# A change to a kernel

A Trainium2 kernel in raw Bass. Each change is traced through the code before it is run; then its result is given, and at the end why.

## The inputs

From the reference program:

~~~python
kernel_name = 'mk_adj_preln_d2_adj_r2_e12f38'
~~~

The reference program's inputs, by name, type and shape:

~~~text
x: float32 [10000, 128]
adj: float32 [10000, 10000]
L0_gnn_item_feat: float32 [10000, 128]
L0_gnn_W_item: float32 [128, 128]
L0_gnn_b_item: float32 [128]
L0_gnn_W_user: float32 [128, 128]
L0_gnn_b_user: float32 [128]
L1_gnn_gcn_w: float32 [128, 128]
L1_gnn_gcn_b: float32 [128]
L1_gnn_ln_g: float32 [128]
L1_gnn_ln_b: float32 [128]
L1_gnn_w_in: float32 [128, 512]
L1_gnn_conv_w: float32 [256, 4]
L1_gnn_conv_b: float32 [256]
L1_gnn_w_xp: float32 [256, 40]
L1_gnn_w_dt: float32 [8, 256]
L1_gnn_b_dt: float32 [256]
L1_gnn_A_log: float32 [256, 16]
L1_gnn_D_skip: float32 [256]
L1_gnn_w_out: float32 [256, 128]
~~~

## The kernel

This version passes the check below. Parts that the changes do not touch are left out, as marked.

~~~python
from contextlib import ExitStack
import concourse.bass as bass
from concourse import mybir
ALU = mybir.AluOpType
ACT = mybir.ActivationFunctionType
F32 = mybir.dt.float32
BF16 = mybir.dt.bfloat16
F32R = mybir.dt.float32r
CONSTS = 7
P = 128
D = 128
NODES = 10000
CW = 512
NC = -(-NODES // CW)
LASTW = NODES - (NC - 1) * CW
FULL = NODES // P
REST = NODES - FULL * P
GT = 3
NG = FULL // GT
RING = 5
FEAT_LOADS = 4
SPLIT = 6
STEPS = 16
NS = 16
DI = 256
HALF = DI // P
RANK = 8
TAPS = 4
EPS = 1e-5
FRONT_ACT = ["h", "square", "lnvar", "rstd", "norm", "norm_hi", "xc0", "xc1", "tap0", "tap1", "z0", "z1",
             "xabs", "xexp", "xln", "xsig", "dt_signed", "bc_hi", "bc_mid",
             "raw0", "abs0", "raw1", "abs1", "dexp", "dln", "zabs", "zexp", "zln", "zsig"]
FRONT_DVE = ["centre", "scaled", "norm_lo", "conv0", "conv1", "conv2", "conv3", "conv4", "conv5", "xmin",
             "dt_pair", "bc_rest", "bc_low", "one_e", "dt", "zmin"]
FRONT_POOL = ["u", "lost", "log", "dtu", "gate"]
FRONT_PE = ["gcn", "mean", "var", "xc0", "xc1", "z0", "z1", "dbc", "dt0", "dt1"]
class Count:
    def __init__(self, i, a, b):
        self.i, self.a, self.b = i, a, b
    def __add__(self, n):
        return Count(self.i, self.a, self.b + n)
    def __sub__(self, n):
        return Count(self.i, self.a, self.b - n)
    def __mul__(self, n):
        return Count(self.i, self.a * n, self.b * n)
def val(c):
    if isinstance(c, Count):
        assert c.b > 0, "a wait that isn't above zero in the first turn"
        return c.i * c.a + c.b if c.b else c.i * c.a
    return c
def act_at(c, name):
    return c * len(FRONT_ACT) + FRONT_ACT.index(name) + 1
def dve_at(c, name):
    return c * len(FRONT_DVE) + FRONT_DVE.index(name) + 1
def pool_at(c, name):
    return c * len(FRONT_POOL) + FRONT_POOL.index(name) + 1
def pe_at(c, name):
    return c * len(FRONT_PE) + FRONT_PE.index(name) + 1
def known(c, least):
    return c is not None and (not isinstance(c, int) or c >= least)
def row_tiles(w):
    return [(r, min(P, w - r * P)) for r in range(-(-w // P))]
def row_parts(w):
    whole, rest = divmod(w, P)
    return [(P, 0, whole)] + ([(rest, whole, whole + 1)] if rest else [])
def gnn_mamba(nc, adj_main, adj_last, adj_rest, x, featT, w_itemT, b_item, w_userT, b_user,
              gcn_w, gcn_b, ln_g, ln_b, w_in, conv_w, conv_b, w_xp, w_dt4, dt_rule, b_dt, A_log, D_skip, w_out, out):
    with ExitStack() as ctx:
        sbuf_start = nc.sbuf_base
        def sem(name):
            return ctx.enter_context(nc.semaphore(name))
        x1_dram = nc.dram_tensor("x1_dram", (NODES, D), F32, kind="Internal").ap()
        ctx.enter_context(nc.sbuf_tensor("all_sbuf", [P, (nc.sbuf_usable_end - nc.sbuf_base) // 4 - 32], F32))
        top = {"both": -(-sbuf_start // 32) * 32}
        def place(where, name, shape, dt=F32):
            size = 2 if dt == BF16 else 4
            for n in shape[1:]:
                size *= n
            t = nc.alloc_sbuf_tensor_at(name, shape, dt, offset=top[where])
            top[where] += -(-size // 32) * 32
            assert top[where] <= nc.sbuf_usable_end, (name, top[where] - nc.sbuf_usable_end)
            return t
        def both(name, shape, dt=F32):
            return place("both", name, shape, dt)
        adjb = both("adjb", [P, RING + 1, GT, CW])
        adjr = both("adjr", [REST, 2, CW])
        node_h = both("node_h", [P, (FULL + 1) * D])
        ident = both("ident", [P, P])
        mean_w = both("mean_w", [P, P])
        gcn_w_s = both("gcn_w_s", [P, D])
        w_in_hi = both("w_in_hi", [P, 2 * DI], F32R)
        w_in_lo = both("w_in_lo", [P, 2 * DI], F32R)
# ... lines 93 to 119 left out
        def rows4(name):
            return place("layer0", name, [P, CW])
# ... lines 122 to 125 left out
        aggT = agg_w[:, :]
        item_raw = [agg_w, x1_w]
        w_in_raw = user_w
        small_raw = userT
        w_itemT_s = place("layer0", "w_itemT_s", [P, D])
        w_userT_s = place("layer0", "w_userT_s", [P, D])
        bias_b = place("layer0", "bias_b", [P, 2, D])
        def pair(name):
            return place("layer1", name, [P, HALF, CW])
        pick = place("layer1", "pick", [P, 2 * NS, P], BF16)
        u = [pair(f"u{k}") for k in range(2)]
        dt = [pair(f"dt{k}") for k in range(2)]
        dtu = [pair(f"dtu{k}") for k in range(2)]
        gate = [pair(f"gate{k}") for k in range(2)]
        ta, tb, gh = pair("ta"), pair("tb"), pair("gh")
        g_s, h_s = gh[:, 0, :], gh[:, 1, :]
        norm_hi = place("layer1", "norm_hi", [P, CW], F32R)
        norm_lo = place("layer1", "norm_lo", [P, CW], F32R)
        parts = [place("layer1", f"parts{k}", [P, CW], BF16) for k in range(2)]
        rest_s = place("layer1", "rest_s", [P, CW])
        dt_pair = place("layer1", "dt_pair", [4 * RANK, CW], F32R)
        x1_in = place("layer1", "x1_in", [P, CW])[:, :].rearrange("p (r d) -> p r d", d=D)
        xc = place("layer1", "xc", [P, HALF, CW + TAPS - 1])
        decay = [pair(f"decay{k}") for k in range(2)]
        drive = [pair(f"drive{k}") for k in range(4)]
        hist = [pair(f"hist{k}") for k in range(2)]
        ysum = [pair(f"ysum{k}") for k in range(2)]
        def bank(name):
            return ctx.enter_context(nc.psum_tensor(name, [P, CW], F32))
        acc = [bank(f"acc{i}") for i in range(2)]
# ... lines 156 to 165 left out
        item_kept = sem("item_kept")
        item_split = sem("item_split")
        slot_in = [sem(f"adj_in{i}") for i in range(RING + 1)]
        rest_in = sem("rest_in")
        group_used = sem("group_used")
        tile_used = sem("tile_used")
        adj_hi_ready = sem("adj_hi_ready")
        adj_split = sem("adj_split")
        item_hi_ready = sem("item_hi_ready")
        item_rest_ready = sem("item_rest_ready")
        w_in_raw_in = sem("w_in_raw_in")
        weights_hi = sem("weights_hi")
        weights_lo = sem("weights_lo")
        pick_cleared = sem("pick_cleared")
        pick_ready = sem("pick_ready")
        acc_full = sem("acc_full")
        acc_read = sem("acc_read")
        x_loaded = sem("x_loaded")
        user_bn = sem("user_bn")
# ... lines 185 to 199 left out
        node_ready = sem("node_ready")
# ... lines 201 to 203 left out
        front_act = sem("front_act")
        front_dve = sem("front_dve")
# ... lines 206 to 224 left out
        def width(c):
            return LASTW if isinstance(c, int) and c == NC - 1 else CW
        def slot_of(g):
            return (g % RING, g // RING) if g < NG - 1 else (RING, 0)
        TURNS = [(NG - 1) // RING] * RING + [1]
        def rounds(fori, one_round):
            def at(f):
                one_round(*[k if 0 <= k < NC else None for k in (f + 1, f, f - 1, f - 2)], f % 2)
            for f in range(-1, 4):
                at(f)
            with fori(0, (NC - 6) // 2) as i:
                for k in range(2):
                    one_round(Count(i, 2, 5 + k), Count(i, 2, 4 + k), Count(i, 2, 3 + k), Count(i, 2, 2 + k), k)
            for f in range(NC - 2, NC + 2):
                at(f)
        def chunks0(fori, one_chunk):
            for c in range(3):
                one_chunk(c, c % 2)
            with fori(0, (NC - 4) // 2) as i:
                one_chunk(Count(i, 2, 3), 1)
                one_chunk(Count(i, 2, 4), 0)
            one_chunk(NC - 1, (NC - 1) % 2)
        item_banks = b_all + c_all
        def items_at(g, all_so_far):
            return [k for k in range(NC) if (4 * k // GT <= g if all_so_far else 4 * k // GT == g)]
        def scan_index(s, f, n):
            return (s, n) if n < NS else (f, n - NS)
        def settled(engine):
            engine.wait_ge(consts, CONSTS)
        @block.sync
        def _(sp):
            def load_feat(k):
                cut = NC // FEAT_LOADS * 4 * P
                e = min((k + 1) * cut, NODES)
                sp.dma_start(node_h[:, k * cut:e], featT[:, k * cut:e]).then_inc(feat_in[k], 16)
            sp.dma_start(w_itemT_s[:, :], w_itemT).then_inc(weights_in, 16)
            load_feat(0)
            sp.dma_start(small_raw[0:1, DI:DI + D], b_item.rearrange("(a n) -> a n", a=1)).then_inc(weights_in, 16)
            sp.dma_start(small_raw[0:1, DI + D:DI + 2 * D], b_user.rearrange("(a n) -> a n", a=1)).then_inc(weights_in, 16)
            sp.dma_start(w_userT_s[:, :], w_userT).then_inc(weights_in, 16)
            sp.dma_start(small_raw[0:4 * RANK, 0:DI], w_dt4).then_inc(weights_in, 16)
            sp.dma_start(dt_rule_c[:, :], dt_rule).then_inc(weights_in, 16)
            sp.dma_start(w_in_raw[:, :], w_in).then_inc(w_in_raw_in, 16)
# ... lines 268 to 305 left out
            def chunk0(c, par):
                for g in range(NG):
                    if not known(c, 1) and g in (1, 6, 13):
                        load_feat((0, 1, 6, 13).index(g))
                    load_adj(0, c, g, par)
                    if g == 18 and known(c, 1):
                        store_x1(c - 1)
                    if g == 0:
                        load_x(c, par)
# ... lines 315 to 343 left out
            def store_out(t, par):
                sp.wait_ge(out_ready, val(t + 1))
                w = width(t)
                if w == CW:
                    sp.dma_start(out[bass.ds(val(t * CW), CW), :].rearrange("(r p) d -> p r d", p=P), x1_in
                                 ).then_inc(out_stored, 16)
                else:
                    whole = w // P * P
                    sp.dma_start(out[t * CW:t * CW + whole, :].rearrange("(r p) d -> p r d", p=P),
                                 x1_in[:, 0:w // P, :]).then_inc(out_stored, 16)
                    sp.dma_start(out[t * CW + whole:NODES, :], x1_in[0:w - whole, w // P, :]
                                 ).then_inc(out_stored, 16)
            def one_round(a, f, s, t, par):
                for g in range(NG):
                    if a is not None:
                        load_adj(1, a, g, 1 - par)
                    if t is not None and g == 2:
                        load_x1(t, par)
                    if t is not None and g == 18:
                        store_out(t, par)
                    if f is None and s is None and t is None and g == 16:
                        store_x1(NC - 1)
                        sp.wait_ge(x1_stored, (NC + 1) * 16)
# ... lines 367 to 369 left out
        def _(pool):
# ... lines 371 to 379 left out
            for k in range(NC):
                n_ = min(4, FULL - 4 * k)
                at_ = slice(4 * k * D, (4 * k + n_) * D)
                pool.wait_ge(item_hi_ready, k + 1)
                nc.gpsimd.tensor_tensor(item_lo[:, at_], item_raw[k % 2][:, 0:n_ * D], item_hi[:, at_].bitcast(F32),
                                        ALU.subtract).then_inc(item_split, 1)
            ld = [(gcn_w_s[:, :], gcn_w),
                  (w_out_s[:, :, :], w_out.rearrange("(h p) d -> p h d", p=P)),
# ... lines 388 to 398 left out
            for dst, src in ld:
                pool.dma_start(dst, src).then_inc(weights1_in, 16)
            def add_up(s, n, par):
                if s is None or n == 0:
                    return
                pool.wait_ge(weighed, val(s * NS + (n + 1)))
                if n > 1:
                    pool.wait_ge(summed, val(s * (NS - 1) + (n - 1)))
                w = width(s)
                y = ysum[par][:, :, 0:w]
                nc.gpsimd.tensor_tensor(y, y, drive[n % 4][:, :, 0:w], ALU.add).then_inc(summed, 1)
            def one_round(a, f, s, t, par):
                if f is None and s is None and t is None:
                    pool.wait_ge(acc_full, NC)
                    nc.gpsimd.memset(pick[:, :, :], 0.0).then_inc(pick_cleared, 1)
                    for k in range(3):
                        pool.wait_ge(pick_cleared, k + 1)
                        nc.gpsimd.affine_select(out=pick[:, :, :], in_=pick[:, :, :], compare_op=ALU.not_equal,
                                                fill=1.0, base=-32 * (k + 1), pattern=[[-1, 2 * NS], [0, P]],
                                                channel_multiplier=1).then_inc(pick_cleared if k < 2 else pick_ready, 1)
                for n in range(STEPS):
                    if n == 0:
                        add_up(t, NS - 1, par)
                    elif f is None or n not in (8, 12, 14):
                        add_up(s, n - 1, 1 - par)
                    if t is not None and n == 3:
                        pool.wait_ge(skip_added, val(t * 2 + 2))
                        pool.wait_ge(front_pool, val(pool_at(t, "gate")))
                        w = width(t)
                        y = ysum[par][:, :, 0:w]
                        nc.gpsimd.tensor_tensor(y, y, gate[par][:, :, 0:w], ALU.mult).then_inc(gated, 1)
                    if f is None:
                        continue
                    w = width(f)
                    if n == 8:
                        pool.wait_ge(front_act, val(act_at(f, "xsig")))
                        nc.gpsimd.tensor_tensor(u[par][:, :, 0:w], u[par][:, :, 0:w], ta[:, :, 0:w],
                                                ALU.mult).then_inc(front_pool, 1)
                        add_up(s, n - 1, 1 - par)
                    if n == 12:
                        pool.wait_ge(front_dve, val(dve_at(f, "one_e")))
                        pool.wait_ge(front_act, val(act_at(f, "dln")))
                        nc.gpsimd.tensor_tensor(gh[:, :, 0:w], ta[:, :, 0:w], gh[:, :, 0:w],
                                                ALU.subtract).then_inc(front_pool, 1)
                        pool.wait_ge(front_pool, val(pool_at(f, "lost")))
                        nc.gpsimd.tensor_tensor(tb[:, :, 0:w], tb[:, :, 0:w], gh[:, :, 0:w],
                                                ALU.add).then_inc(front_pool, 1)
                        add_up(s, n - 1, 1 - par)
                    if n == 14:
                        pool.wait_ge(front_dve, val(dve_at(f, "dt")))
                        if known(f, 2):
                            pool.wait_ge(drive_ready, val((f - 1) * NS))
                        nc.gpsimd.tensor_tensor(dtu[par][:, :, 0:w], dt[par][:, :, 0:w], u[par][:, :, 0:w],
                                                ALU.mult).then_inc(front_pool, 1)
                        add_up(s, n - 1, 1 - par)
                    if n == 15:
                        pool.wait_ge(front_act, val(act_at(f, "zsig")))
                        nc.gpsimd.tensor_tensor(gate[par][:, :, 0:w], gate[par][:, :, 0:w], ta[:, :, 0:w],
                                                ALU.mult).then_inc(front_pool, 1)
            rounds(pool.Fori, one_round)
        @block.scalar
        def _(act):
# ... lines 461 to 468 left out
            def item_part1(k):
                n_ = min(4, FULL - 4 * k)
                act.wait_ge(item_kept, k + 1)
                nc.scalar.activation(item_hi[:, 4 * k * D:(4 * k + n_) * D], item_raw[k % 2][:, 0:n_ * D],
                                     ACT.Copy).then_inc(item_hi_ready, 1)
            def take_lnv(k, w, stat, count):
                act.wait_ge(stat, val(count))
                for rows, a, b in row_parts(w):
                    ins = nc.scalar.activation(lnv[0:rows, k, a:b], moments[0:rows, k, a:b, 1], ACT.Ln,
                                               bias=eps_c[0:rows, :])
                return ins
            def take_rstd(k, w, lnv_done, count):
                act.wait_ge(lnv_done, val(count))
                for rows, a, b in row_parts(w):
                    ins = nc.scalar.activation(rstd4[0:rows, k, a:b], lnv[0:rows, k, a:b], ACT.Exp, scale=-0.5)
                return ins
            def normed(k, w, src, shift_done, count, write):
                act.wait_ge(shift_done, val(count))
                for r, rows in row_tiles(w):
                    ins = nc.scalar.activation(write(r, rows), src[0:rows, r, :], ACT.Relu,
                                               bias=nmr4[0:rows, k, r:r + 1], scale=rstd4[0:rows, k, r:r + 1])
                return ins
            def keep_acc(c, cc, par, dst):
                w = width(c)
                act.wait_ge(acc_full, val(cc + 1))
                return nc.scalar.activation(dst[:, 0:w], acc[par][:, 0:w], ACT.Copy)
            def node_rows(c):
                node = node_h[:, :].rearrange("p (t d) -> p t d", d=D)
                if isinstance(c, int):
                    write = lambda r, rows: node[0:rows, c * 4 + r, :]
                else:
                    write = lambda r, rows: node_h[0:rows, bass.ds(val(c * CW + r * D), D)]
                normed(1, width(c), x1_s, x1_shift, c + 1, write).then_inc(node_ready, 1)
            def split_hi(c, g, w):
                slot, turn = slot_of(g)
                act.wait_ge(slot_in[slot], val((c * TURNS[slot] + turn + 1) * 16))
                for j in range(GT):
                    t = g * GT + j
                    if t >= SPLIT or known(c, 1):
                        act.wait_ge(tile_used, val(c * FULL + t - SPLIT + 1))
                    nc.scalar.activation(adj_hi[:, t % SPLIT, 0:w], adjb[:, slot, j, 0:w], ACT.Copy
                                         ).then_inc(adj_hi_ready, 1)
            def chunk0(c, par):
                w = width(c)
                for g in range(NG):
# ... lines 514 to 534 left out
                    if g == 17:
                        if known(c, 1):
                            act.wait_ge(rows_done, val(c))
                        act.wait_ge(userT_done, val(c + 1))
                        nc.scalar.activation(userT[:, 0:w], misc[1][:, 0:w], ACT.Copy).then_inc(userT_kept, 1)
                    if known(c, 1) and g == 19:
                        node_rows(c - 1)
# ... lines 542 to 546 left out
            def decays(c, m, par):
                if c is None:
                    return
                if m == 0:
                    act.wait_ge(front_dve, val(dve_at(c, "dt")))
                if m >= 2 or known(c, 1):
                    act.wait_ge(scanned, val(c * NS + (m - 1)))
                w = width(c)
                for h in range(HALF):
                    ins = nc.scalar.activation(decay[m % 2][:, h, 0:w], dt[par][:, h, 0:w], ACT.Exp,
                                               scale=Aneg_c[:, h, m:m + 1])
                ins.then_inc(decay_ready, 1)
            def keep_state(c, m):
                if c is None:
                    return
                act.wait_ge(scanned, val(c * NS + (m + 1)))
                w = width(c)
                nc.scalar.activation(state[:, m, :], hist[m % 2][:, :, w - 1], ACT.Copy).then_inc(state_kept, 1)
            def one_round(a, f, s, t, par):
                if f is None and s is None and t is None:
                    act.wait_ge(rows_done, NC - 1)
                    keep_acc(NC - 1, NC - 1, (NC - 1) % 2, aggT).then_inc(acc_read, 1)
                    take_lnv(1, LASTW, x1_stat, NC).then_inc(x1_lnv, 1)
                    take_rstd(1, LASTW, x1_lnv, NC).then_inc(x1_rstd, 1)
                    node_rows(NC - 1)
                    return
                for n in range(STEPS):
                    c, m = scan_index(s, f, n + 1)
                    if n + 1 < NS:
                        decays(c, m, 1 - par)
                    c, m = (t, NS - 1) if n == 0 else (s, n - 1)
                    keep_state(c, m)
                    if f is None:
                        continue
                    w = width(f)
                    if n == 0:
                        if known(f, 1):
# ... lines 584 to 589 left out
                    if n == 2:
                        act.wait_ge(front_dve, val(dve_at(f, "centre")))
                        nc.scalar.activation(g_s[:, 0:w], h_s[:, 0:w], ACT.Square).then_inc(front_act, 1)
                    if n == 3:
# ... lines 594 to 598 left out
                    if n == 4:
                        act.wait_ge(front_dve, val(dve_at(f, "scaled")))
                        nc.scalar.activation(h_s[:, 0:w], h_s[:, 0:w], ACT.Identity, bias=ln_b_c[:, :],
                                             scale=ln_g_c[:, :]).then_inc(front_act, 1)
                        act.wait_ge(front_act, val(act_at(f, "norm")))
                        nc.scalar.activation(norm_hi[:, 0:w], h_s[:, 0:w], ACT.Copy).then_inc(front_act, 1)
                    if n == 5:
                        for h in range(HALF):
# ... lines 607 to 674 left out
        def _(dve):
# ... lines 676 to 696 left out
            def stat_ops(k, w, src):
                for r, rows in row_tiles(w):
                    ins = nc.vector.bn_stats(stats[0:rows, k, r, :], src[0:rows, r, :])
                return ins
            def aggr_ops(k, w):
                for r, rows in row_tiles(w):
                    ins = nc.vector.bn_aggr(moments[0:rows, k, r, :], stats[0:rows, k, r, :])
                return ins
            def shift_ops(k, w):
                for rows, a, b in row_parts(w):
                    ins = nc.vector.scalar_tensor_tensor(out=nmr4[0:rows, k, a:b], in0=moments[0:rows, k, a:b, 0],
                                                         scalar=-1.0, in1=rstd4[0:rows, k, a:b],
                                                         op0=ALU.mult, op1=ALU.mult)
                return ins
            def rows_bias(c):
                dve.wait_ge(rows_done, val(c + 1))
                if known(c, 1):
                    dve.wait_ge(x1_stored, val(c * 16))
                    dve.wait_ge(node_ready, val(c))
                m = misc[0][:, :].rearrange("p (r d) -> p r d", d=D)
                for rows, a, b in row_parts(width(c)):
                    ins = nc.vector.tensor_tensor(x1_s[0:rows, a:b, :], m[0:rows, a:b, :],
                                                  bias_b[0:rows, 1:2, :].broadcast_to([rows, b - a, D]), ALU.add)
                ins.then_inc(rows_biased, 1)
            def rows_x1(c, par):
                dve.wait_ge(rows_biased, val(c + 1))
                for rows, a, b in row_parts(width(c)):
                    ins = nc.vector.scalar_tensor_tensor(out=x1_s[0:rows, a:b, :], in0=x1_s[0:rows, a:b, :],
                                                         scalar=0.0, in1=x_in[par][0:rows, a:b, :],
                                                         op0=ALU.max, op1=ALU.add)
                ins.then_inc(x1_ready, 1)
            def rows_stats(c):
                dve.wait_ge(x1_ready, val(c + 1))
                stat_ops(1, width(c), x1_s).then_inc(x1_bn, 1)
            def rows_moments(c):
                settled(dve)
                dve.wait_ge(x1_bn, val(c + 1))
                aggr_ops(1, width(c)).then_inc(x1_stat, 1)
            def rows_shift(c):
                dve.wait_ge(x1_rstd, val(c + 1))
                shift_ops(1, width(c)).then_inc(x1_shift, 1)
            def split_lo(c, g, w):
                slot, _ = slot_of(g)
                for j in range(GT):
                    t = g * GT + j
                    dve.wait_ge(adj_hi_ready, val(c * FULL + t + 1))
                    nc.vector.tensor_tensor(adj_lo[:, t % SPLIT, 0:w], adjb[:, slot, j, 0:w],
                                            adj_hi[:, t % SPLIT, 0:w].bitcast(F32), ALU.subtract
                                            ).then_inc(adj_split, 1)
# ... lines 746 to 776 left out
            def drives(c, m, par):
                if c is None:
                    return
                dve.wait_ge(b_spread, val(c * NS + (m + 1)))
                if m == 0:
                    dve.wait_ge(front_pool, val(pool_at(c, "dtu")))
                if m >= 4 or known(c, 1):
                    dve.wait_ge(scanned, val(c * NS + (m - 3)))
                if m >= 5:
                    dve.wait_ge(summed, val(c * (NS - 1) + (m - 4)))
                elif m < 4 and known(c, 1):
                    dve.wait_ge(summed, val((c - 1) * (NS - 1) + (m + 12)))
                w = width(c)
                nc.vector.tensor_tensor(drive[m % 4][:, :, 0:w], dtu[par][:, :, 0:w],
                                        b_all[m % 2][:, None, 0:w].broadcast_to([P, HALF, w]),
                                        ALU.mult).then_inc(drive_ready, 1)
            def scans(c, m):
                if c is None:
                    return
                w = width(c)
                dve.wait_ge(decay_ready, val(c * NS + (m + 1)))
                dve.wait_ge(drive_ready, val(c * NS + (m + 1)))
                if m >= 2 or known(c, 1):
                    dve.wait_ge(weighed, val(c * NS + (m - 1)))
                    dve.wait_ge(state_kept, val(c * NS + (m - 1)))
                for h in range(HALF):
                    ins = nc.vector.tensor_tensor_scan(hist[m % 2][:, h, 0:w], decay[m % 2][:, h, 0:w],
                                                       drive[m % 4][:, h, 0:w], state[:, m, h:h + 1],
                                                       ALU.mult, ALU.add)
                ins.then_inc(scanned, 1)
# ... lines 807 to 813 left out
                if m == 0:
                    dst = ysum[par]
                    if known(c, 2):
                        dve.wait_ge(projected, val(c - 1))
                nc.vector.tensor_tensor(dst[:, :, 0:w], hist[m % 2][:, :, 0:w],
                                        c_all[m % 2][:, None, 0:w].broadcast_to([P, HALF, w]),
                                        ALU.mult).then_inc(weighed, 1)
            def one_round(a, f, s, t, par):
                if f is None and s is None and t is None:
                    rows_bias(NC - 1)
                    rows_x1(NC - 1, (NC - 1) % 2)
                    rows_stats(NC - 1)
                    rows_moments(NC - 1)
                    rows_shift(NC - 1)
                    dve.wait_ge(node_ready, NC)
                    nc.vector.memset(xc[:, :, 0:TAPS - 1], 0.0).then_inc(conv_tail, 1)
                    dve.wait_ge(x1_stored, (NC + 1) * 16)
                    return
                for n in range(STEPS):
                    if n + 1 < NS:
                        drives(s, n + 1, 1 - par)
                    scans(s, n)
                    if n == 0:
                        weighs(t, NS - 1, par)
                    else:
                        weighs(s, n - 1, 1 - par)
                    if t is not None and n == 2:
                        w = width(t)
                        dve.wait_ge(summed, val((t + 1) * (NS - 1)))
# ... lines 843 to 858 left out
                    if n == 2:
                        dve.wait_ge(front_pe, val(pe_at(f, "mean")))
                        nc.vector.tensor_tensor(h_s[:, 0:w], h_s[:, 0:w], misc[1][:, 0:w],
                                                ALU.subtract).then_inc(front_dve, 1)
                    if n == 3:
                        dve.wait_ge(front_act, val(act_at(f, "rstd")))
                        nc.vector.tensor_tensor(h_s[:, 0:w], h_s[:, 0:w], g_s[:, 0:w],
                                                ALU.mult).then_inc(front_dve, 1)
                    if n == 4:
                        dve.wait_ge(front_act, val(act_at(f, "norm_hi")))
                        nc.vector.tensor_tensor(norm_lo[:, 0:w], h_s[:, 0:w], norm_hi[:, 0:w].bitcast(F32),
                                                ALU.subtract).then_inc(front_dve, 1)
                    if n == 6:
                        dve.wait_ge(front_act, val(act_at(f, "tap1")))
                        for k in range(TAPS - 1):
                            for h in range(HALF):
                                j = k * HALF + h
                                if j >= HALF:
                                    dve.wait_ge(front_dve, val(dve_at(f, f"conv{j - HALF}")))
                                nc.vector.scalar_tensor_tensor(
                                    out=u[par][:, h, 0:w], in0=xc[:, h, k:k + w], scalar=conv_w_c[:, h, k:k + 1],
                                    in1=u[par][:, h, 0:w], op0=ALU.mult, op1=ALU.add).then_inc(front_dve, 1)
                        dve.wait_ge(front_dve, val(dve_at(f, "conv5")))
                        nc.vector.tensor_copy(xc[:, :, 0:TAPS - 1], xc[:, :, w:w + TAPS - 1]).then_inc(conv_tail, 1)
                    if n in (8, 15):
                        x_, src = ("x", u) if n == 8 else ("z", gate)
                        dve.wait_ge(front_act, val(act_at(f, x_ + "ln")))
                        nc.vector.scalar_tensor_tensor(out=ta[:, :, 0:w], in0=src[par][:, :, 0:w], scalar=0.0,
                                                       in1=ta[:, :, 0:w], op0=ALU.min,
                                                       op1=ALU.subtract).then_inc(front_dve, 1)
                    if n == 10:
                        dve.wait_ge(front_act, val(act_at(f, "bc_hi")))
                        nc.vector.scalar_tensor_tensor(out=dt_pair[:, 0:w], in0=misc[0][0:4 * RANK, 0:w],
                                                       scalar=dt_rule_c[:, 0:1], in1=rest_s[0:4 * RANK, 0:w],
                                                       op0=ALU.mult, op1=ALU.add).then_inc(front_dve, 1)
                        nc.vector.tensor_tensor(rest_s[64:128, 0:w], misc[0][64:128, 0:w], parts[par][64:128, 0:w],
                                                ALU.subtract).then_inc(front_dve, 1)
                    if n == 11:
                        dve.wait_ge(front_act, val(act_at(f, "bc_mid")))
                        nc.vector.tensor_tensor(parts[par][96:128, 0:w], rest_s[96:128, 0:w], parts[par][96:128, 0:w],
                                                ALU.subtract).then_inc(front_dve, 1)
                        dve.wait_ge(front_act, val(act_at(f, "dexp")))
                        nc.vector.tensor_scalar(gh[:, :, 0:w], ta[:, :, 0:w], 1.0, -1.0, ALU.add,
                                                ALU.add).then_inc(front_dve, 1)
                    if n == 13:
                        dve.wait_ge(front_pool, val(pool_at(f, "log")))
                        nc.vector.scalar_tensor_tensor(out=dt[par][:, :, 0:w], in0=dt[par][:, :, 0:w], scalar=0.0,
                                                       in1=tb[:, :, 0:w], op0=ALU.max,
                                                       op1=ALU.add).then_inc(front_dve, 1)
                    if n == STEPS - 1:
                        drives(f, 0, par)
            rounds(dve.Fori, one_round)
        @block.tensor
        def _(pe):
# ... lines 913 to 920 left out
            def item_products(k):
                pe.wait_ge(feat_in[k // (NC // FEAT_LOADS)], 16)
                if k >= 4:
                    pe.wait_ge(item_kept, k - 3)
                for t in range(4 * k, min(4 * k + 4, FULL + 1)):
                    rows = P if t < FULL else REST
                    ins = nc.tensor.matmul(item_banks[k % 4][0:rows, (t % 4) * D:(t % 4 + 1) * D],
                                           node_h[:, t * P:t * P + rows], w_itemT_s[:, :], start=True, stop=True)
                ins.then_inc(item_done, 1)
            for k in range(3):
                item_products(k)
            def products(layer, c, par, step):
# ... lines 933 to 936 left out
                for t in range(FULL * step // STEPS, FULL * (step + 1) // STEPS):
# ... lines 938 to 940 left out
                    if layer == 0:
                        if isinstance(c, int) and c == 0 and t % 4 == 0:
                            if t // 4 + 3 < NC:
                                item_products(t // 4 + 3)
                            pe.wait_ge(item_split, t // 4 + 1)
                        pe.wait_ge(adj_split, val(cc * FULL + t + 1))
                        hi, lo = adj_hi[:, t % SPLIT, 0:w], adj_lo[:, t % SPLIT, 0:w]
                        nc.tensor.matmul(acc[par][:, 0:w], item_lo[:, cols], hi, start=(t == 0), stop=False)
                        nc.tensor.matmul(acc[par][:, 0:w], item_hi[:, cols], lo, start=False, stop=False)
                        ins = nc.tensor.matmul(acc[par][:, 0:w], item_hi[:, cols], hi, start=False, stop=False)
                        ins.then_inc(tile_used, 1)
                    else:
                        if j == 0:
                            pe.wait_ge(slot_in[slot], val((cc * TURNS[slot] + turn + 1) * 16))
                            if isinstance(c, int) and c == 0:
                                pe.wait_ge(node_ready, ((g + 1) * GT - 1) // 4 + 1)
                        ins = nc.tensor.matmul(acc[par][:, 0:w], node_h[:, cols], adjb[:, slot, j, 0:w],
                                               start=(t == 0), stop=False)
                        if j == GT - 1:
                            ins.then_inc(group_used, 1)
                if step == STEPS - 1:
                    if layer == 0 and isinstance(c, int) and c == 0:
                        pe.wait_ge(item_rest_ready, 1)
                    pe.wait_ge(rest_in, val((cc + 1) * 16))
                    if layer == 1 and isinstance(c, int) and c == 0:
                        pe.wait_ge(node_ready, NC)
                    rest = item_rest[:, :] if layer == 0 else node_h[0:REST, FULL * D:(FULL + 1) * D]
                    nc.tensor.matmul(acc[par][:, 0:w], rest, adjr[:, par, 0:w],
                                     start=False, stop=True).then_inc(acc_full, 1)
            def turn_rows(c, par):
                w = width(c)
                pe.wait_ge(acc_read, val(c + 1))
                pe.wait_ge(userT_kept, val(c + 1))
                if known(c, 1):
                    pe.wait_ge(rows_biased, val(c))
                for r, rows in row_tiles(w):
                    o = misc[0][0:rows, r * D:(r + 1) * D]
                    nc.tensor.matmul(o, aggT[:, r * P:r * P + rows], ident[:, :], start=True, stop=False)
                    ins = nc.tensor.matmul(o, userT[:, r * P:r * P + rows], w_userT_s[:, :], start=False,
                                           stop=True)
                ins.then_inc(rows_done, 1)
# ... lines 982 to 994 left out
                        ins.then_inc(userT_done, 1)
            chunks0(pe.Fori, chunk0)
            def in_product(q, w):
                o, cols = misc[q % HALF][:, 0:w], slice(q * P, (q + 1) * P)
                nc.tensor.matmul(o, w_in_lo[:, cols], norm_hi[:, 0:w], start=True, stop=False)
                nc.tensor.matmul(o, w_in_hi[:, cols], norm_lo[:, 0:w], start=False, stop=False)
                return nc.tensor.matmul(o, w_in_hi[:, cols], norm_hi[:, 0:w], start=False, stop=True)
            def spread(c, m, dst, sel, par, done):
                w = width(c)
                nc.tensor.matmul(dst[m % 2][:, 0:w], pick[:, sel + m, :], parts[par][:, 0:w], start=True,
                                 stop=True).then_inc(done, 1)
            def one_round(a, f, s, t, par):
                for n in range(STEPS):
                    if s is not None:
                        if n >= 2 or known(s, 1):
                            pe.wait_ge(weighed, val(s * NS + (n - 1)))
                        spread(s, n, c_all, NS, 1 - par, c_spread)
                    c, m = scan_index(s, f, n + 2)
                    if c is not None and not (n + 2 >= NS and f is None):
                        if m == 0:
                            pe.wait_ge(front_dve, val(dve_at(c, "bc_low")))
                            if not known(c, 1):
                                pe.wait_ge(pick_ready, 1)
# ... lines 1018 to 1079 left out
_INS = ["adj_main", "adj_last", "adj_rest", "x", "featT", "w_itemT", "b_item", "w_userT", "b_user", "gcn_w", "gcn_b",
# ... lines 1081 to 1085 left out
    top = FULL * P
# ... lines 1087 to 1104 left out
def kernel(**inputs):
    import concourse.bacc as bacc
    from concourse.bass_utils import run_bass_kernel_spmd
    nc = bacc.Bacc("TRN2", target_bir_lowering=False, num_devices=1)
    arrays = laid_out(inputs)
    args = [nc.dram_tensor(f"in_{k}", arrays[k].shape, F32, kind="ExternalInput").ap() for k in _INS]
    out = nc.dram_tensor("out_rows", (NODES, D), F32, kind="ExternalOutput").ap()
    gnn_mamba(nc, *args, out)
    r = run_bass_kernel_spmd(nc, [{f"in_{k}": arrays[k] for k in _INS}], core_ids=[0])
    return r.results[0]["out_rows"]
~~~

## The check

Each version is built for the chip and then run in the instruction-level simulator with its race detector on. The run must end, and the outputs must be finite and agree with the reference within bounds. A version can fail by a data race, a semaphore race, a deadlock, NaN or inf, wrong values, a read of memory that it has not written, or a refusal by the build. The simulator fills memory that was never written with NaN and refuses most reads of bytes that still belong to an earlier tile.

## Change 1, to the kernel above

~~~diff
--- before.py
+++ after.py
@@ -20,6 +20,9 @@
 RING = 5
 FEAT_LOADS = 4
 SPLIT = 6
+SPLIT1 = list(range(2, NG, 3))
+BY_DVE = SPLIT1[1::4]
+BY_POOL = [g for g in SPLIT1 if g not in BY_DVE]
 STEPS = 16
 NS = 16
 DI = 256
@@ -72,14 +75,18 @@
         x1_dram = nc.dram_tensor("x1_dram", (NODES, D), F32, kind="Internal").ap()
         ctx.enter_context(nc.sbuf_tensor("all_sbuf", [P, (nc.sbuf_usable_end - nc.sbuf_base) // 4 - 32], F32))
         top = {"both": -(-sbuf_start // 32) * 32}
+        start = {}
         def place(where, name, shape, dt=F32):
             size = 2 if dt == BF16 else 4
             for n in shape[1:]:
                 size *= n
+            start[name] = top[where]
             t = nc.alloc_sbuf_tensor_at(name, shape, dt, offset=top[where])
             top[where] += -(-size // 32) * 32
             assert top[where] <= nc.sbuf_usable_end, (name, top[where] - nc.sbuf_usable_end)
             return t
+        def over(other, skip, name, shape, dt):
+            return nc.alloc_sbuf_tensor_at(name, shape, dt, offset=start[other] + skip)
         def both(name, shape, dt=F32):
             return place("both", name, shape, dt)
         adjb = both("adjb", [P, RING + 1, GT, CW])
@@ -132,18 +139,23 @@
         bias_b = place("layer0", "bias_b", [P, 2, D])
         def pair(name):
             return place("layer1", name, [P, HALF, CW])
-        pick = place("layer1", "pick", [P, 2 * NS, P], BF16)
+        pick = place("layer1", "pick", [P, 2 * NS], BF16)
+        node_hi = place("layer1", "node_hi", [P, len(SPLIT1), GT * D], F32R)
+        node_lo = over("node_h", 0, "node_lo", [P, (FULL + 1) * D], F32R)
+        adj1_hi = place("layer1", "adj1_hi", [P, 2, GT, CW], F32R)
+        adj1_lo = over("adjb", 0, "adj1_lo", [P, RING + 1, GT, CW], F32R)
         u = [pair(f"u{k}") for k in range(2)]
         dt = [pair(f"dt{k}") for k in range(2)]
         dtu = [pair(f"dtu{k}") for k in range(2)]
         gate = [pair(f"gate{k}") for k in range(2)]
         ta, tb, gh = pair("ta"), pair("tb"), pair("gh")
+        half_bytes = 4 * CW
         g_s, h_s = gh[:, 0, :], gh[:, 1, :]
-        norm_hi = place("layer1", "norm_hi", [P, CW], F32R)
-        norm_lo = place("layer1", "norm_lo", [P, CW], F32R)
+        norm_hi = over("tb", 0, "norm_hi", [P, CW], F32R)
+        norm_lo = over("tb", half_bytes, "norm_lo", [P, CW], F32R)
         parts = [place("layer1", f"parts{k}", [P, CW], BF16) for k in range(2)]
-        rest_s = place("layer1", "rest_s", [P, CW])
-        dt_pair = place("layer1", "dt_pair", [4 * RANK, CW], F32R)
+        rest_s = over("gh", 0, "rest_s", [P, CW], F32)
+        dt_pair = over("gh", half_bytes, "dt_pair", [4 * RANK, CW], F32R)
         x1_in = place("layer1", "x1_in", [P, CW])[:, :].rearrange("p (r d) -> p r d", d=D)
         xc = place("layer1", "xc", [P, HALF, CW + TAPS - 1])
         decay = [pair(f"decay{k}") for k in range(2)]
@@ -172,6 +184,11 @@
         adj_hi_ready = sem("adj_hi_ready")
         adj_split = sem("adj_split")
         item_hi_ready = sem("item_hi_ready")
+        node_hi_ready = sem("node_hi_ready")
+        node_split = sem("node_split")
+        adj1_hi_ready = sem("adj1_hi_ready")
+        adj1_split_dve = sem("adj1_split_dve")
+        adj1_split_pool = sem("adj1_split_pool")
         item_rest_ready = sem("item_rest_ready")
         w_in_raw_in = sem("w_in_raw_in")
         weights_hi = sem("weights_hi")
@@ -244,6 +261,19 @@
                 one_chunk(Count(i, 2, 3), 1)
                 one_chunk(Count(i, 2, 4), 0)
             one_chunk(NC - 1, (NC - 1) % 2)
+        def split_steps(n):
+            return [g for g in SPLIT1 if max(g * GT * STEPS // FULL - 1, 0) == n]
+        def second_part1(engine, compute, a, n, mine, done):
+            if a is None:
+                return
+            w = width(a)
+            for g in split_steps(n):
+                if g in mine:
+                    engine.wait_ge(adj1_hi_ready, val(a * len(SPLIT1) + (SPLIT1.index(g) + 1)))
+                    slot, _ = slot_of(g)
+                    compute.tensor_tensor(adj1_lo[:, slot, :, 0:w], adjb[:, slot, :, 0:w],
+                                          adj1_hi[:, SPLIT1.index(g) % 2, :, 0:w].bitcast(F32), ALU.subtract
+                                          ).then_inc(done, 1)
         item_banks = b_all + c_all
         def items_at(g, all_so_far):
             return [k for k in range(NC) if (4 * k // GT <= g if all_so_far else 4 * k // GT == g)]
@@ -410,13 +440,14 @@
             def one_round(a, f, s, t, par):
                 if f is None and s is None and t is None:
                     pool.wait_ge(acc_full, NC)
-                    nc.gpsimd.memset(pick[:, :, :], 0.0).then_inc(pick_cleared, 1)
+                    nc.gpsimd.memset(pick[:, :], 0.0).then_inc(pick_cleared, 1)
                     for k in range(3):
                         pool.wait_ge(pick_cleared, k + 1)
-                        nc.gpsimd.affine_select(out=pick[:, :, :], in_=pick[:, :, :], compare_op=ALU.not_equal,
-                                                fill=1.0, base=-32 * (k + 1), pattern=[[-1, 2 * NS], [0, P]],
+                        nc.gpsimd.affine_select(out=pick[:, :], in_=pick[:, :], compare_op=ALU.not_equal,
+                                                fill=1.0, base=-32 * (k + 1), pattern=[[-1, 2 * NS]],
                                                 channel_multiplier=1).then_inc(pick_cleared if k < 2 else pick_ready, 1)
                 for n in range(STEPS):
+                    second_part1(pool, nc.gpsimd, a, n, BY_POOL, adj1_split_pool)
                     if n == 0:
                         add_up(t, NS - 1, par)
                     elif f is None or n not in (8, 12, 14):
@@ -562,15 +593,39 @@
                 act.wait_ge(scanned, val(c * NS + (m + 1)))
                 w = width(c)
                 nc.scalar.activation(state[:, m, :], hist[m % 2][:, :, w - 1], ACT.Copy).then_inc(state_kept, 1)
+            def first_part1(a, n):
+                if a is None:
+                    return
+                w = width(a)
+                for g in split_steps(n):
+                    k = SPLIT1.index(g)
+                    slot, turn = slot_of(g)
+                    act.wait_ge(slot_in[slot], val(((a + NC) * TURNS[slot] + (turn + 1)) * 16)
+                                if isinstance(a, Count) else ((a + NC) * TURNS[slot] + turn + 1) * 16)
+                    if k >= 2:
+                        act.wait_ge(group_used, val(a * NG + (SPLIT1[k - 2] + 1)))
+                    elif known(a, 1):
+                        act.wait_ge(group_used, val((a - 1) * NG + (SPLIT1[k - 2] + 1)))
+                    nc.scalar.activation(adj1_hi[:, k % 2, :, 0:w], adjb[:, slot, :, 0:w], ACT.Copy
+                                         ).then_inc(adj1_hi_ready, 1)
             def one_round(a, f, s, t, par):
                 if f is None and s is None and t is None:
                     act.wait_ge(rows_done, NC - 1)
                     keep_acc(NC - 1, NC - 1, (NC - 1) % 2, aggT).then_inc(acc_read, 1)
+                    for k, g in enumerate(SPLIT1):
+                        act.wait_ge(node_ready, ((g + 1) * GT - 1) // 4 + 1)
+                        nc.scalar.activation(node_hi[:, k, :], node_h[:, g * GT * D:(g + 1) * GT * D], ACT.Copy
+                                             ).then_inc(node_hi_ready, 1)
+                    for n in range(2):
+                        first_part1(a, n)
                     take_lnv(1, LASTW, x1_stat, NC).then_inc(x1_lnv, 1)
                     take_rstd(1, LASTW, x1_lnv, NC).then_inc(x1_rstd, 1)
                     node_rows(NC - 1)
+                    for n in range(2, STEPS):
+                        first_part1(a, n)
                     return
                 for n in range(STEPS):
+                    first_part1(a, n)
                     c, m = scan_index(s, f, n + 1)
                     if n + 1 < NS:
                         decays(c, m, 1 - par)
@@ -820,6 +875,13 @@
                                         ALU.mult).then_inc(weighed, 1)
             def one_round(a, f, s, t, par):
                 if f is None and s is None and t is None:
+                    for k, g in enumerate(SPLIT1):
+                        cols = slice(g * GT * D, (g + 1) * GT * D)
+                        dve.wait_ge(node_hi_ready, k + 1)
+                        nc.vector.tensor_tensor(node_lo[:, cols], node_h[:, cols], node_hi[:, k, :].bitcast(F32),
+                                                ALU.subtract).then_inc(node_split, 1)
+                    for n in range(2):
+                        second_part1(dve, nc.vector, a, n, BY_DVE, adj1_split_dve)
                     rows_bias(NC - 1)
                     rows_x1(NC - 1, (NC - 1) % 2)
                     rows_stats(NC - 1)
@@ -827,9 +889,12 @@
                     rows_shift(NC - 1)
                     dve.wait_ge(node_ready, NC)
                     nc.vector.memset(xc[:, :, 0:TAPS - 1], 0.0).then_inc(conv_tail, 1)
+                    for n in range(2, STEPS):
+                        second_part1(dve, nc.vector, a, n, BY_DVE, adj1_split_dve)
                     dve.wait_ge(x1_stored, (NC + 1) * 16)
                     return
                 for n in range(STEPS):
+                    second_part1(dve, nc.vector, a, n, BY_DVE, adj1_split_dve)
                     if n + 1 < NS:
                         drives(s, n + 1, 1 - par)
                     scans(s, n)
@@ -949,6 +1014,22 @@
                         nc.tensor.matmul(acc[par][:, 0:w], item_hi[:, cols], lo, start=False, stop=False)
                         ins = nc.tensor.matmul(acc[par][:, 0:w], item_hi[:, cols], hi, start=False, stop=False)
                         ins.then_inc(tile_used, 1)
+                    elif g in SPLIT1:
+                        k = SPLIT1.index(g)
+                        if j == 0:
+                            if g in BY_DVE:
+                                pe.wait_ge(adj1_split_dve, val(c * len(BY_DVE) + (BY_DVE.index(g) + 1)))
+                            else:
+                                pe.wait_ge(adj1_split_pool, val(c * len(BY_POOL) + (BY_POOL.index(g) + 1)))
+                            if isinstance(c, int) and c == 0:
+                                pe.wait_ge(node_split, k + 1)
+                        hi, lo = adj1_hi[:, k % 2, j, 0:w], adj1_lo[:, slot, j, 0:w]
+                        feat_hi = node_hi[:, k, j * D:(j + 1) * D]
+                        nc.tensor.matmul(acc[par][:, 0:w], node_lo[:, cols], hi, start=False, stop=False)
+                        nc.tensor.matmul(acc[par][:, 0:w], feat_hi, lo, start=False, stop=False)
+                        ins = nc.tensor.matmul(acc[par][:, 0:w], feat_hi, hi, start=False, stop=False)
+                        if j == GT - 1:
+                            ins.then_inc(group_used, 1)
                     else:
                         if j == 0:
                             pe.wait_ge(slot_in[slot], val((cc * TURNS[slot] + turn + 1) * 16))
@@ -1001,7 +1082,7 @@
                 return nc.tensor.matmul(o, w_in_hi[:, cols], norm_hi[:, 0:w], start=False, stop=True)
             def spread(c, m, dst, sel, par, done):
                 w = width(c)
-                nc.tensor.matmul(dst[m % 2][:, 0:w], pick[:, sel + m, :], parts[par][:, 0:w], start=True,
+                nc.tensor.matmul(dst[m % 2][:, 0:w], pick[:, sel + m:sel + m + 1].broadcast_to([P, P]), parts[par][:, 0:w], start=True,
                                  stop=True).then_inc(done, 1)
             def one_round(a, f, s, t, par):
                 for n in range(STEPS):
~~~

### Trace

1. The diff, in order.
 - Constants: `SPLIT1 = range(2, NG, 3)`, `BY_DVE`, `BY_POOL`.
 - `start` and `over` add aliases.
 - `pick` shrinks to `[P, 32]`. New: `node_hi`, `adj1_hi` (layer1), `node_lo` over `node_h`, `adj1_lo` over `adjb`.
 - `norm_hi`/`norm_lo` move over `tb`; `rest_s`/`dt_pair` move over `gh`.
 - Five semaphores are added.
 - `split_steps` and `second_part1` subtract on Pool or DVE.
 - Pool: 2-D pick build and one call per step.
 - ACT: `first_part1` and the `node_hi` copies.
 - DVE: the `node_lo` subtractions and `second_part1` calls.
 - PE: a split branch with three matmuls; `spread` broadcasts one pick column.

2. Numbers. FULL = 78, NG = 26, NC = 20. SPLIT1 = 2,5,8,11,14,17,20,23. BY_DVE = SPLIT1[1::4] = 5,17, the other six go to Pool. `g*48//78 - 1` gives steps 0,2,3,5,7,9,11,13. PE reaches tiles 6,15,24,33,42,51,60,69 in steps 1,3,5,6,8,10,12,14. Each split is issued at least one step before use.

3. Space. Layer1 is now 64 + 12288 + 12288 + four double pairs 32768 + ta/tb/gh 12288 + parts 2048 + x1_in 2048 + xc 4128 + decay/drive/hist/ysum 40960 = 118880 bytes. Before, it was 110624. The total cannot be formed, as lines 93 to 119 are left out. Layer 0 must hold item_hi and item_lo (79872), adj_hi and adj_lo (24576), and several 2048-byte rows, which is about as large and already fits. Nothing printed exceeds the limit.

4. Do the new early layer1 writes hit live layer0 bytes? ACT writes `node_hi` only after `keep_acc`, whose line is `act.wait_ge(acc_full, val(cc + 1))` = 20. That is after the last layer0 product, so items and adjacency parts are dead. The row buffers (`agg_w`, `x1_w`) are still live, and `rows4` is defined after the left-out region; their offset is not printed. The passing kernel already overwrote the first 8192 bytes at this point; the new writes reach 24640. With the large item buffers ahead of the row buffers these stay inside dead data, but the placement itself is an unseen line. No printed line shows an overlap.

5. First-touch of `node_hi`. The largest wait is g=23: 71//4+1 = 18. `node_rows(18)` ran in chunk 19, making 19 available. DVE then waits `node_hi_ready, k + 1` before writing `node_lo` on top of `node_h`. These columns end at tile 71, while `node_rows(NC - 1)` writes tiles 76 to 78. PE waits `node_split, k + 1` before reading. Unsplit groups and the rest tile use other columns, so the in-place overwrite is not seen by an fp32 reader.

6. Slot data. The PE split branch drops `slot_in`. Is the load still ordered? ACT waits `slot_in[slot]` at (a+20)*5+turn+1 times 16: for a=0, g=2 this is 101*16. Pool or DVE waits `adj1_hi_ready` a*8+k+1; PE waits the split semaphore c*6+i+1 or c*2+i+1. The chain is complete. `adj1_lo` writes exactly the element positions it reads from `adjb`. `group_used` is still incremented at j=2 of each split group, so NG per chunk holds, and the next load is released only after the low part is read.

7. `adj1_hi` has two halves. k=2 waits group 2 of the same chunk (a*26+3). For a≥1, k=0 waits (a-1)*26+21 from `SPLIT1[-2]`=20, and k=1 waits (a-1)*26+24 from group 23. These are the last users of each half. That PE completion also implies the Pool or DVE reader finished, as PE waited on it. In the loop, a=2i+5 gives positive counts. The final chunk has width 272 on all engines.

8. Deadlock in a steady round. ACT at n=7 (g=14) needs the load of slot 4, which needs group 9, tiles 27 to 29, finished in PE step 6. It also needs group 8, step 5. For n=5 the load needs group 6, PE step 4; for n=3 group 3, step 2; for n=13 group 18, step 11. PE step k, in the printed waits, needs ACT, DVE and Pool only up to step k: `spread(s, n)` needs `weighed` from DVE step n-1. The cycle is open.

9. Deadlock in the first round. ACT issues g=2, then waits `x1_stat, NC`. DVE reaches `rows_bias(19)`, which waits `rows_done` 20 from PE. Group 5's high part comes after `node_rows(NC - 1)`, and PE needs it in step 3. So `turn_rows(19)` must precede step 3's products. The PE call is in left-out `one_round` lines; `for n in range(2)` matches a turn within the first steps, but this is not proven. The SP store at g=16 waits on `x1_ready`, which DVE supplies before its n≥2 splits. Group 17's load follows it, and DVE's final wait on `x1_stored` comes last, so that part is free.

10. `norm_hi`/`norm_lo` over `tb`. Writers are at n=4, PE reads for xc0 to z1, and ACT's z1 step follows those products. `tb` is used by `log` and `dt` at n=12, 13. The next norm_hi waits `scaled`, which DVE issues after `dt`. The writer of `tb` is unseen; the order list places `dln` long after z1. Closed as far as printed.

11. `rest_s`/`dt_pair` over `gh`. g_s is last read by `scaled` and h_s by `norm_lo`, both before `dt_signed` and `dt_pair` (n=10). Then `one_e` overwrites all of `gh`. Its wait on `dexp` follows raw0/raw1 in the ACT order, which need PE's dt products, so `dt_pair` has been read; `bc_mid` is also earlier. `bc_low` reads `rest_s` on the same in-order DVE queue before `one_e`. The offset 4*CW = 2048 is exactly half of gh.

12. Legality. `pick[:, j:j+1].broadcast_to([P, P])` is a stationary operand of column step 0, and the Trainium skill's TensorE page gives −1023 to 1024 as the allowed column-step range for fast weight load. It yields the same 128 equal columns as before. GpSimd touches SBUF only. The new F32R operands come from Copy or subtract outputs with F32R dtype. Group 0 carries `start=True`, and no split group holds tile 0, so the accumulation bits are not cleared midway, which agrees with the `first_mm` rule of the skill's PSUM page.

13. Values. hi·hi + hi·lo + lo·hi repeats the layer 0 scheme, so the error is only the dropped lo·lo.

14. Weighing. No fault follows from printed lines. The riskiest new access is PE's read of `adj1_lo` inside `adjb`, closed by the split wait together with `group_used`. The residual doubt is the first-round order around `turn_rows(19)` and the unseen offsets. The forecast is that the version passes.

Verdict before the run: it passes the check (chance of passing: 78 in 100).

### Result

The version failed with a data race.

~~~text
RaceCondition: Single-core race (core 0)
WRITE(gh_107) without proper synchronization with prior op READ(rest_s_112) which is DVE instruction #2010, but this WRITE is only synchronized with DVE instructions through #2009.
Prior Instruction I-7477 : DVE TensorTensor wait:S[front_act]>=19 out=[dt.bfloat16@parts0_110_set+49152:[[512, 32], [1, 512]]] in=[dt.float32@rest_s_112_set+49152:[[512, 32], [1, 512]], dt.bfloat16@parts0_110_set+49152:[[512, 32], [1, 512]]] op=AluOpType.subtract  update:S[front_dve]++1
Current Instruction I-7479 : DVE TensorScalarPtr wait:S[front_act]>=24 out=[dt.float32@gh_107_set:[[1024, 128], [1, 1024]]] in=[dt.float32@ta_105_set:[[1024, 128], [1, 1024]], 1, -1] op0=AluOpType.add reverse0=False op1=AluOpType.add reverse1=False apply_transpose=False is_tensor_scalar_addr=False is_scalar_tensor_tensor=False is_tensor_tensor_scan=False negate_second_output=False  update:S[front_dve]++1
~~~

## Trying a fix

The message names two DVE instructions of the step n == 11. The prior one, `bc_low`, waits for `front_act` 19 (`bc_mid`) and reads `rest_s[96:128]`; it is #2010. The current one, `one_e`, waits for `front_act` 24 (`dexp`) and writes all of `gh`, yet it is ordered only behind DVE through #2009. The change set this off with `rest_s = over("gh", 0, ...)`: before it, the two ops shared no bytes. Step 11 relied on the in-order DVE queue, but queue order does not make the earlier read complete. A repair can make `one_e` wait for the `front_dve` count of `bc_low`. Placing `rest_s` apart again would undo the saving. The reads of `dt_pair` are covered by `dexp`, and `norm_lo` over `tb` is ordered through ACT's wait for `scaled`.

~~~diff
--- before.py
+++ after.py
@@ -963,4 +963,5 @@
                         nc.vector.tensor_tensor(parts[par][96:128, 0:w], rest_s[96:128, 0:w], parts[par][96:128, 0:w],
                                                 ALU.subtract).then_inc(front_dve, 1)
+                        dve.wait_ge(front_dve, val(dve_at(f, "bc_low")))
                         dve.wait_ge(front_act, val(act_at(f, "dexp")))
                         nc.vector.tensor_scalar(gh[:, :, 0:w], ta[:, :, 0:w], 1.0, -1.0, ALU.add,
~~~

`bc_low` has index 12 in `FRONT_DVE`, so the wait asks for c*16 + 13, and that increment comes from the DVE instruction directly before it. It needs nothing from `one_e`, so it cannot close a cycle, and it adds no memory. The remaining risk is another race that this one hid, above all where left-out ACT lines write `tb` or `gh`, or in the later loop rounds. The other printed overlaps have transitive waits, so a pass is likely. Chance of passing: 83 in 100.

The patched version passed the check.

The run confirms that waiting for the `front_dve` count of `bc_low` cures the fault in the simulator; the patched version was not run on a chip. All overlays stay, and only `one_e` waits for one more operation. That `dexp` covers the reads of `dt_pair` rests on left-out PE and ACT lines: the pass fits it but does not prove it.

## Why change 1 failed

The message shows the rule: the checker wants a DVE write that follows a DVE read of the same bytes in an earlier instruction to be ordered by a wait or an explicit drain that covers the read's completion, and does not accept queue order in its place. Before the change, `rest_s` had its own space.

A chip is likely unharmed. In the Vector engine page's held-instruction model, `one_e` starts its input and output in quadrant 0, while `bc_low` left quadrant 3 for both, so `one_e` starts only after `bc_low` finishes. No vendor document describes that model. If it holds, the added wait orders a pair that the chip orders already, and makes that order explicit for the checker.

The trace in hindsight. Step 11 went wrong. It met the exact pair and closed it with "`bc_low` reads `rest_s` on the same in-order DVE queue before `one_e`". That takes issue order for completion order. The Vector engine page says the DRAIN after each op does not make a same-engine read-after-write safe; for this write-after-read it gives no general promise, and step 11 did not invoke the quadrant rule that would hold `one_e`. Step 14 carried the error on with "No fault follows from printed lines": the missing wait stands in the printed DVE lines of n == 11.

The conv chain at n == 6 waits on `front_dve` for DVE's own earlier results, a printed sign that the kernel orders same-engine pairs explicitly. The patched version does the same here.

The sums in step 3 and the schedule in steps 2, 7 and 8 recount correctly. No run showed a second fault.

To carry over. When a buffer is laid over another, list each last access through one name and the next access through the other, where either of them writes. For each such pair in which at least one is a compute instruction on DVE, ACT or Pool, a pair on the same DVE queue included, find a wait or an explicit drain that covers the earlier instruction's completion, directly or through other waits, as this checker demands.
